# A change to a kernel

A Trainium2 kernel in raw Bass. Each change is traced through the code before it is run; then its result is given, and at the end why.

## The inputs

From the reference program:

~~~python
kernel_name = 'mk_flamingo_gated_d1_seqx_r8_9343a5'
~~~

The reference program's inputs, by name, type and shape:

~~~text
x: float32 [8, 128, 512]
ctx_4096: float32 [8, 128, 512]
mask_BxSxS2_ff1: float32 [8, 128, 128]
g_xattn: float32 [1]
g_ffn: float32 [1]
L0_xattn_wq: float32 [512, 4096]
L0_xattn_wk: float32 [512, 1024]
L0_xattn_wv: float32 [512, 1024]
L0_xattn_wo: float32 [4096, 512]
L0_ffn_W_gate: float32 [1376, 512]
L0_ffn_W_up: float32 [1376, 512]
L0_ffn_W_down: float32 [512, 1376]
~~~

## The kernel

This version passes the check below.

~~~python
from contextlib import ExitStack
import concourse.bass as bass
from concourse import mybir
P = 128
F32 = mybir.dt.float32
F32R = mybir.dt.float32r
ALU = mybir.AluOpType
ACT = mybir.ActivationFunctionType
AX_X = mybir.AxisListType.X
LN_EPS = 1e-5
MASKED = -1e9
NO_BOUND = 3e38
WARM = 8
RING = 8
def gated_cross_attention_block(
    nc: bass.Bass,
    x: bass.AP,
    ctx_t: bass.AP,
    mask: bass.AP,
    gates: bass.AP,
    wq: bass.AP,
    wk: bass.AP,
    wv: bass.AP,
    wo: bass.AP,
    w_ffn: bass.AP,
    rope: bass.AP,
    ident: bass.AP,
    out: bass.AP,
):
    B, S, DM = x.shape
    KC = DM // P
    G = wk.shape[0]
    HPG = wo.shape[1]
    FC = w_ffn.shape[0]
    HALF = B // 2
    ROWS = HALF * S
    UNITS = G * B
    PAIRS = G // 2
    STEPS = 2 * FC
    assert S == P and ROWS == 512 and DM == 512 and HPG == 4 and B == 8 and G == 8
    rope_order = [(0, 0, 0), (0, 1, 0)]
    rope_order += [(0, half, 1 + h) for half in range(2) for h in range(HPG)]
    rope_order += [(g, half, j) for g in range(1, G) for half in range(2) for j in range(1 + HPG)]
    rope_no = {unit: n for n, unit in enumerate(rope_order)}
    def rope_units(g, b):
        if g + 1 == G:
            return []
        half, h = b // HALF, b % HALF
        units = [(g + 1, half, 0)] if h == 0 else []
        return units + [(g + 1, half, 1 + h)]
    def late_weights(g, b):
        if b == 0 and g + 1 < G:
            return [("q", g + 1, 3)]
        if b in (1, 2) and g % 2 == 0 and g // 2 + 1 < PAIRS:
            return [("v", g // 2 + 1, b - 1)]
        if b >= 5 and g + 2 < G:
            return ([("k", g + 2, 0)] if b == 5 else []) + [("q", g + 2, b - 5)]
        if 1 <= b <= 5 and g == G - 1:
            return [[("gate", 0, 0), ("up", 0, 0), ("gate", 1, 0), ("up", 1, 0), ("down", 0, 0)][b - 1]]
        return []
    def step_weights(t):
        blocks = [("down", t + 1, 0)] if t + 1 < STEPS else []
        return blocks + ([("gate", t + 2, 0), ("up", t + 2, 0)] if t + 2 < STEPS else [])
    blocks = [("v", 0, 0), ("v", 0, 1), ("k", 0, 0)] + [("q", 0, h) for h in range(HPG)]
    blocks += [("o", 0, h) for h in range(HPG)] + [("k", 1, 0)] + [("q", 1, h) for h in range(3)]
    for g in range(G):
        if g >= 1:
            blocks += [("o", g, h) for h in range(HPG)]
        for b in range(B):
            blocks += late_weights(g, b)
    for t in range(STEPS):
        blocks += step_weights(t)
    block_no = {blk: n for n, blk in enumerate(blocks)}
    assert len(block_no) == len(blocks)
    dve_blocks = [("v", 0, 0), ("v", 0, 1), ("k", 0, 0)] + [("o", g, h) for g in (0, G - 1) for h in range(HPG)]
    pool_blocks = [blk for blk in blocks if blk not in dve_blocks]
    with ExitStack() as ctx:
        def sb(name, shape, dt=F32):
            return ctx.enter_context(nc.sbuf_tensor(name, shape, dt))
        def sem(name):
            return ctx.enter_context(nc.semaphore(name))
        xn_hi = sb("xn_hi", [P, 2, KC, ROWS], F32R)
        xn_lo = sb("xn_lo", [P, 2, KC, ROWS], F32R)
        c_hi = sb("c_hi", [P, 2, KC, ROWS], F32R)
        c_lo = sb("c_lo", [P, 2, KC, ROWS], F32R)
        wq_hi = sb("wq_hi", [P, HPG, KC * P], F32R)
        wq_lo = sb("wq_lo", [P, HPG, KC * P], F32R)
        wk_hi = sb("wk_hi", [P, KC * P], F32R)
        wk_lo = sb("wk_lo", [P, KC * P], F32R)
        wv_hi = sb("wv_hi", [P, KC, 2 * P], F32R)
        wv_lo = sb("wv_lo", [P, KC, 2 * P], F32R)
        wo_hi = sb("wo_hi", [P, HPG, DM], F32R)
        wo_lo = sb("wo_lo", [P, HPG, DM], F32R)
        v_hi = sb("v_hi", [P, B, 2 * P], F32R)
        v_lo = sb("v_lo", [P, B, 2 * P], F32R)
        pt_hi = sb("pt_hi", [P, HPG * P], F32R)
        pt_lo = sb("pt_lo", [P, HPG * P], F32R)
        ot_hi = sb("ot_hi", [P, 2, HPG * P], F32R)
        ot_lo = sb("ot_lo", [P, 2, HPG * P], F32R)
        acc = sb("acc", [P, B, DM])
        raw = sb("raw", [P, RING, DM])
        q_rot = sb("q_rot", [P, 2, HPG, ROWS])
        k_rot = sb("k_rot", [P, 2, ROWS])
        bound = sb("bound", [P, B, S])
        tables = sb("tables", [P, 4, P])
        cos_q, sin_q, cos_k, sin_k = (tables[:, n, :] for n in range(4))
        idn = sb("idn", [P, P])
        swap = sb("swap", [P, 2, ROWS])
        rope_c = sb("rope_c", [P, 2, ROWS])
        rope_s = sb("rope_s", [P, 2, ROWS])
        prob = sb("prob", [P, 3, HPG, P])
        nmax = sb("nmax", [P, 2, HPG])
        rsum = sb("rsum", [P, 2, HPG])
        rinv = sb("rinv", [P, 2, HPG])
        stats = sb("stats", [P, B, 6])
        meanvar = sb("meanvar", [P, B, 2])
        vareps = sb("vareps", [P, B])
        rstd = sb("rstd", [P, B])
        minus_mean = sb("minus_mean", [P, B])
        shift = sb("shift", [P, B])
        minus_half = sb("minus_half", [P, B])
        gate_in = sb("gate_in", [P, 2])
        gate_tanh = sb("gate_tanh", [P, 2])
        rows_first = prob[:, 0:2, :, :].rearrange("p n h k -> p n (h k)")
        rows_last = q_rot[:, 0, 0:2, :]
        bank = [ctx.enter_context(nc.psum_tensor(f"bank{n}", [P, 512], F32)) for n in range(8)]
        ps_rope = [bank[0], bank[1]]
        ps_v_first = [bank[2], bank[7], bank[5], bank[6]]
        ps_v = bank[2]
        ps_s = [bank[3], bank[7]]
        ps_pt, ps_o, ps_wo = bank[4], bank[5], bank[6]
        ps_x_first = [bank[4], bank[3]]
        ps_x_last = [bank[0], bank[1], bank[0], bank[1], bank[3], bank[4], bank[7], bank[2]]
        ps_gate = [bank[0], bank[1]]
        ps_up = [bank[2], bank[7]]
        ps_y = [bank[5], bank[6], bank[3], bank[4]]
        FW = 3 * DM
        flat_hi = c_hi[:, :, :, :].rearrange("p a k r -> p (a k r)")
        flat_lo = c_lo[:, :, :, :].rearrange("p a k r -> p (a k r)")
        fw_hi = [flat_hi[:, n * FW:(n + 1) * FW] for n in range(2)]
        fw_lo = [flat_lo[:, n * FW:(n + 1) * FW] for n in range(2)]
        silu = [rope_c[:, n, :] for n in range(2)]
        hid = [prob[:, n, :, :].rearrange("p h k -> p (h k)") for n in range(2)]
        hid_hi = [ot_hi[:, n, :] for n in range(2)]
        hid_lo = [ot_lo[:, n, :] for n in range(2)]
        ident_in, tables_in, mask_in, gates_in = sem("ident_in"), sem("tables_in"), sem("mask_in"), sem("gates_in")
        x_in = [sem(f"x_in{b}") for b in range(B)]
        c_in = [sem(f"c_in{b}") for b in range(B)]
        w_in = [sem(f"w_in{n}") for n in range(RING)]
        out_stored = sem("out_stored")
        w_hi_ok, w_lo_ok, w_lo_dve_ok = sem("w_hi_ok"), sem("w_lo_ok"), sem("w_lo_dve_ok")
        c_hi_ok, c_lo_ok, c_lo_dve_ok = sem("c_hi_ok"), sem("c_lo_ok"), sem("c_lo_dve_ok")
        ln_stats, ln_aggr, ln_var, ln_rstd, ln_shift, ln_rows = (
            sem(n) for n in ("ln_stats", "ln_aggr", "ln_var", "ln_rstd", "ln_shift", "ln_rows"))
        half_ok = sem("half_ok")
        xt_done, xn_hi_ok, xn_lo_ok = sem("xt_done"), sem("xn_hi_ok"), sem("xn_lo_ok")
        bound_cmp, bound_ok, tanh_ok = sem("bound_cmp"), sem("bound_ok"), sem("tanh_ok")
        rope_done, swap_ok, cos_ok, sin_ok, rot_ok = (
            sem(n) for n in ("rope_done", "swap_ok", "cos_ok", "sin_ok", "rot_ok"))
        v_done, v_hi_ok, v_lo_ok = sem("v_done"), sem("v_hi_ok"), sem("v_lo_ok")
        s_done, s_bound_ok, s_max_ok, exp_ok, rinv_ok, prob_ok = (
            sem(n) for n in ("s_done", "s_bound_ok", "s_max_ok", "exp_ok", "rinv_ok", "prob_ok"))
        pt_done, pt_hi_ok, pt_lo_ok = sem("pt_done"), sem("pt_hi_ok"), sem("pt_lo_ok")
        o_done, ot_hi_ok, ot_lo_ok = sem("o_done"), sem("ot_hi_ok"), sem("ot_lo_ok")
        wo_done, acc_ok = sem("wo_done"), sem("acc_ok")
        gate_done, up_done, dn_done = sem("gate_done"), sem("up_done"), sem("dn_done")
        silu_ok, hid_ok, hid_hi_ok, hid_lo_ok, y_done, y_ok = (
            sem(n) for n in ("silu_ok", "hid_ok", "hid_hi_ok", "hid_lo_ok", "y_done", "y_ok"))
        C_DVE = (0, 2, 5)
        C_POOL = tuple(b for b in range(B) if b not in C_DVE)
        def f32(ap):
            return ap.bitcast(F32)
        def part(t, b):
            return t[:, b // HALF, :, (b % HALF) * P:(b % HALF + 1) * P]
        def c_raw(b):
            return q_rot[:, b // HALF, b % HALF, :]
        def chunks(ap):
            return ap.rearrange("p (k r) -> p k r", k=KC)
        def heads(ap):
            return ap.rearrange("p (h r) -> p h r", h=HPG)
        def over_heads(ap):
            return ap.unsqueeze(1).broadcast_to([P, HPG, P])
        def rotated(unit):
            g, half, j = unit
            return k_rot[:, half, :] if j == 0 else q_rot[:, half, j - 1, :]
        def v_cols(g):
            return slice((g % 2) * P, (g % 2 + 1) * P)
        def weight(blk, hi):
            kind, n, m = blk
            if kind == "q":
                return (wq_hi if hi else wq_lo)[:, m, :]
            if kind == "k":
                return (wk_hi if hi else wk_lo)[:, :]
            if kind == "v":
                return (wv_hi if hi else wv_lo)[:, 2 * m:2 * m + 2, :].rearrange("p k r -> p (k r)")
            if kind == "o":
                return (wo_hi if hi else wo_lo)[:, m, :]
            at = ("gate", "up", "down").index(kind) * DM
            return (fw_hi if hi else fw_lo)[n % 2][:, at:at + DM]
        def weight_split(blk):
            if blk in dve_blocks:
                return w_lo_dve_ok, dve_blocks.index(blk) + 1
            return w_lo_ok, pool_blocks.index(blk) + 1
        block = ctx.enter_context(nc.Block())
        @block.sync
        def _(sp):
            def load_c(b):
                sp.dma_start(c_raw(b), ctx_t[b].rearrange("p k r -> p (k r)")).then_inc(c_in[b], 16)
            def load_x(b):
                sp.dma_start(acc[:, b, :], x[b]).then_inc(x_in[b], 16)
            def load_w(blk):
                n = block_no[blk]
                kind, i, m = blk
                if n >= RING:
                    sp.wait_ge(*weight_split(blocks[n - RING]))
                if kind == "q":
                    of = wq[i, m]
                elif kind == "k":
                    of = wk[i]
                elif kind == "v":
                    of = wv[i, m]
                elif kind == "o":
                    of = wo[i, m]
                else:
                    of = w_ffn[i % FC, ("gate", "up", "down").index(kind)]
                sp.dma_start(raw[:, n % RING, :], of).then_inc(w_in[n % RING], 16)
            def store(b):
                sp.wait_ge(y_ok, b + 1)
                sp.dma_start(out[b], acc[:, b, :]).then_inc(out_stored, 16)
            sp.dma_start(idn[:, :], ident).then_inc(ident_in, 16)
            load_c(0)
            load_w(("v", 0, 0))
            load_w(("v", 0, 1))
            for b in range(1, HALF):
                load_c(b)
            load_w(("k", 0, 0))
            for b in range(HALF):
                load_x(b)
            for b in range(HALF, B):
                load_c(b)
            sp.dma_start(tables[:, :, :], rope.rearrange("n p r -> p n r")).then_inc(tables_in, 16)
            for h in range(HPG):
                load_w(("q", 0, h))
            for b in range(HALF, B):
                load_x(b)
            sp.dma_start(bound[:, :, :], mask).then_inc(mask_in, 16)
            sp.dma_start(gate_in[:, :], gates).then_inc(gates_in, 16)
            for h in range(HPG):
                load_w(("o", 0, h))
            load_w(("k", 1, 0))
            for h in range(3):
                load_w(("q", 1, h))
            for g in range(G):
                if g >= 1:
                    for h in range(HPG):
                        load_w(("o", g, h))
                for b in range(B):
                    for blk in late_weights(g, b):
                        load_w(blk)
            for t in range(STEPS):
                for blk in step_weights(t):
                    load_w(blk)
                if t == FC + 1:
                    for b in range(HALF):
                        store(b)
            for b in range(HALF, B):
                store(b)
            sp.wait_ge(out_stored, 16 * B)
        @block.tensor
        def _(pe):
            def product(out_ps, lhs, rhs, first=True, last=True):
                (lh, ll), (rh, rl) = lhs, rhs
                pe.matmul(out_ps, lh, rh, start=first, stop=False)
                pe.matmul(out_ps, lh, rl, start=False, stop=False)
                return pe.matmul(out_ps, ll, rh, start=False, stop=last)
            def weights_ready(blk):
                pe.wait_ge(*weight_split(blk))
            def context_ready(b):
                if b in C_DVE:
                    pe.wait_ge(c_lo_dve_ok, C_DVE.index(b) + 1)
                else:
                    pe.wait_ge(c_lo_ok, C_POOL.index(b) + 1)
            def keep_clock(products):
                for _ in range(products):
                    pe.matmul(bank[3][:, 0:P], idn[:, :], idn[:, :], start=True, stop=True)
            def transpose_x(b, rows, ps):
                for k in range(KC):
                    mm = pe.transpose(ps[:, k * P:(k + 1) * P], rows[:, b % 2, k * P:(k + 1) * P], idn[:, :])
                mm.then_inc(xt_done, 1)
            def first_transpose_x(b):
                pe.wait_ge(ln_rows, b + 1)
                if b >= 2:
                    pe.wait_ge(xn_lo_ok, b - 1)
                transpose_x(b, rows_first, ps_x_first[b % 2])
            def last_transpose_x(b):
                pe.wait_ge(ln_rows, B + b + 1)
                if b in (2, 3):
                    pe.wait_ge(xn_lo_ok, B + b - 1)
                elif b in (6, 7):
                    pe.wait_ge(hid_ok, b - 4)
                transpose_x(b, rows_last, ps_x_last[b])
            def project_v(pair, b):
                n = pair * B + b
                if pair == 0:
                    context_ready(b)
                    weights_ready(("v", 0, 1))
                    if b >= 4:
                        pe.wait_ge(v_lo_ok, b - 3)
                    ps = ps_v_first[b % 4]
                else:
                    weights_ready(("v", pair, 1))
                    pe.wait_ge(v_lo_ok, n)
                    ps = ps_v
                for k in range(KC):
                    mm = product(ps[:, 0:2 * P], (part(c_hi, b)[:, k, :], part(c_lo, b)[:, k, :]),
                                 (wv_hi[:, k, :], wv_lo[:, k, :]), k == 0, k == KC - 1)
                mm.then_inc(v_done, 1)
            def project_rope(unit):
                g, half, j = unit
                n = rope_no[unit]
                if n >= 2:
                    pe.wait_ge(cos_ok, n - 1)
                if j == 0:
                    weights_ready(("k", g, 0))
                    w, act = (wk_hi[:, :], wk_lo[:, :]), (c_hi, c_lo)
                else:
                    weights_ready(("q", g, j - 1))
                    w, act = (wq_hi[:, j - 1, :], wq_lo[:, j - 1, :]), (xn_hi, xn_lo)
                for k in range(KC):
                    c = slice(k * P, (k + 1) * P)
                    mm = product(ps_rope[n % 2][:, :], (w[0][:, c], w[1][:, c]),
                                 (act[0][:, half, k, :], act[1][:, half, k, :]), k == 0, k == KC - 1)
                mm.then_inc(rope_done, 1)
            def scores(u):
                g, b = u // B, u % B
                half, r = b // HALF, slice((b % HALF) * P, (b % HALF + 1) * P)
                pe.wait_ge(rot_ok, rope_no[(g, half, HPG)] + 1)
                if u >= 2:
                    pe.wait_ge(exp_ok, u - 1)
                for h in range(HPG):
                    mm = pe.matmul(ps_s[u % 2][:, h * P:(h + 1) * P], q_rot[:, half, h, r], k_rot[:, half, r],
                                   start=True, stop=True)
                mm.then_inc(s_done, 1)
            def spread_probs(u):
                pe.wait_ge(prob_ok, u + 1)
                if u >= 1:
                    pe.wait_ge(pt_lo_ok, u)
                for h in range(HPG):
                    mm = pe.transpose(ps_pt[:, h * P:(h + 1) * P], prob[:, u % 3, h, :], idn[:, :])
                mm.then_inc(pt_done, 1)
            def weigh_values(u):
                g, b = u // B, u % B
                pe.wait_ge(pt_lo_ok, u + 1)
                pe.wait_ge(v_lo_ok, g // 2 * B + b + 1)
                if u >= 1:
                    pe.wait_ge(ot_lo_ok, u)
                product(ps_o[:, :], (v_hi[:, b, v_cols(g)], v_lo[:, b, v_cols(g)]),
                        (pt_hi[:, :], pt_lo[:, :])).then_inc(o_done, 1)
            def project_out(u):
                pe.wait_ge(ot_lo_ok, u + 1)
                if u >= 1:
                    pe.wait_ge(acc_ok, u)
                for h in range(HPG):
                    weights_ready(("o", u // B, h))
                    c = slice(h * P, (h + 1) * P)
                    product(ps_wo[:, :], (ot_hi[:, u % 2, c], ot_lo[:, u % 2, c]), (wo_hi[:, h, :], wo_lo[:, h, :]),
                            h == 0, h == HPG - 1).then_inc(wo_done, 1)
            def gate_or_up(t, kind, ps, done):
                weights_ready((kind, t, 0))
                half, at = t // FC, ("gate", "up").index(kind) * DM
                for k in range(KC):
                    c = slice(at + k * P, at + (k + 1) * P)
                    mm = product(ps[:, :], (fw_hi[t % 2][:, c], fw_lo[t % 2][:, c]),
                                 (xn_hi[:, half, k, :], xn_lo[:, half, k, :]), k == 0, k == KC - 1)
                mm.then_inc(done, 1)
            def gate(t):
                if t == 0 or t == FC:
                    pe.wait_ge(xn_lo_ok, B + HALF * (t // FC + 1))
                if t >= 2:
                    pe.wait_ge(silu_ok, t - 1)
                gate_or_up(t, "gate", ps_gate[t % 2], gate_done)
            def up(t):
                if t in (3, 4):
                    pe.wait_ge(xn_lo_ok, B + t + 4)
                elif t >= 2:
                    pe.wait_ge(hid_ok, t - 1)
                gate_or_up(t, "up", ps_up[t % 2], up_done)
            def down(t):
                first, last = t % FC == 0, t % FC == FC - 1
                pe.wait_ge(hid_lo_ok, t + 1)
                weights_ready(("down", t, 0))
                if t == FC:
                    pe.wait_ge(y_ok, HALF)
                for r in range(HALF):
                    if t == 0 and r == 1:
                        pe.wait_ge(acc_ok, UNITS)
                    if t == 0 and r >= 2:
                        pe.wait_ge(xn_lo_ok, B + r + 3)
                    c = slice(r * P, (r + 1) * P)
                    mm = product(ps_y[r][:, :], (hid_hi[t % 2][:, c], hid_lo[t % 2][:, c]),
                                 (fw_hi[t % 2][:, 2 * DM:], fw_lo[t % 2][:, 2 * DM:]), first, last)
                    if last:
                        mm.then_inc(y_done, 1)
                    elif r == HALF - 1:
                        mm.then_inc(dn_done, 1)
            pe.wait_ge(ident_in, 16)
            keep_clock(WARM)
            for b in range(4):
                project_v(0, b)
            project_rope((0, 0, 0))
            project_v(0, 4)
            project_v(0, 5)
            first_transpose_x(0)
            first_transpose_x(1)
            project_v(0, 6)
            project_v(0, 7)
            first_transpose_x(2)
            first_transpose_x(3)
            project_rope((0, 1, 0))
            pe.wait_ge(xn_lo_ok, HALF)
            project_rope((0, 0, 1))
            first_transpose_x(4)
            first_transpose_x(5)
            project_rope((0, 0, 2))
            first_transpose_x(6)
            first_transpose_x(7)
            project_rope((0, 0, 3))
            project_rope((0, 0, 4))
            pe.wait_ge(xn_lo_ok, B)
            project_rope((0, 1, 1))
            project_rope((0, 1, 2))
            pe.wait_ge(bound_ok, 1)
            scores(0)
            scores(1)
            project_rope((0, 1, 3))
            project_rope((0, 1, 4))
            scores(2)
            spread_probs(0)
            scores(3)
            for g in range(G):
                for b in range(B):
                    u = g * B + b
                    units = rope_units(g, b)
                    if u == 0:
                        project_rope(units[0])
                        weigh_values(0)
                        spread_probs(1)
                        project_rope(units[1])
                        continue
                    weigh_values(u)
                    if u + 1 < UNITS:
                        spread_probs(u + 1)
                    project_out(u - 1)
                    if u + 3 < UNITS:
                        scores(u + 3)
                    if g % 2 == 1 and g // 2 + 1 < PAIRS:
                        project_v(g // 2 + 1, b)
                    for unit in units:
                        project_rope(unit)
                    if g == G - 1 and 2 <= b <= 5:
                        last_transpose_x(b - 2)
                    if g == G - 1 and b == 6:
                        gate(0)
                    if g == G - 1 and b == 7:
                        up(0)
            project_out(UNITS - 1)
            gate(1)
            last_transpose_x(4)
            up(1)
            last_transpose_x(5)
            down(0)
            for t in range(1, STEPS):
                if t + 1 < STEPS:
                    gate(t + 1)
                    up(t + 1)
                if t <= 2:
                    last_transpose_x(t + 5)
                down(t)
        @block.scalar
        def _(act):
            def split_c(b):
                act.wait_ge(c_in[b], 16)
                act.activation(part(c_hi, b), chunks(c_raw(b)), ACT.Copy).then_inc(c_hi_ok, 1)
            def split_w(blk):
                n = block_no[blk]
                kind, i, m = blk
                act.wait_ge(w_in[n % RING], 16 * (n // RING + 1))
                if kind == "v" and i >= 1:
                    act.wait_ge(v_done, i * B)
                elif kind == "k" and i >= 1:
                    act.wait_ge(rope_done, rope_no[(i - 1, 1, 0)] + 1)
                elif kind == "q" and i >= 1:
                    act.wait_ge(rope_done, rope_no[(i - 1, 1, 1 + m)] + 1)
                elif kind == "o" and i >= 1:
                    act.wait_ge(wo_done, (i * B - 1) * HPG + m + 1)
                elif kind in ("gate", "up", "down") and i < 2:
                    act.wait_ge(rope_done, rope_no[(G - 1, 1, 0)] + 1)
                elif kind == "gate":
                    act.wait_ge(gate_done, i - 1)
                elif kind == "up":
                    act.wait_ge(up_done, i - 1)
                elif kind == "down":
                    if i - 2 == FC - 1:
                        act.wait_ge(y_done, HALF)
                    else:
                        act.wait_ge(dn_done, i - 1 if i - 2 < FC - 1 else i - 2)
                act.activation(weight(blk, True), raw[:, n % RING, :], ACT.Copy).then_inc(w_hi_ok, 1)
            def take_xn(b, total, ps):
                act.wait_ge(xt_done, total + 1)
                act.activation(part(xn_hi, b), chunks(ps[:, :]), ACT.Copy).then_inc(xn_hi_ok, 1)
            def first_row(b):
                act.wait_ge(ln_shift, b // HALF + 1)
                if b >= 2:
                    act.wait_ge(xt_done, b - 1)
                act.activation(rows_first[:, b % 2, :], acc[:, b, :], ACT.Identity,
                               bias=shift[:, b:b + 1], scale=rstd[:, b:b + 1]).then_inc(ln_rows, 1)
            def last_row(b):
                act.wait_ge(ln_shift, 2 + b + 1)
                if b >= 2:
                    act.wait_ge(xt_done, B + b - 1)
                act.activation(rows_last[:, b % 2, :], acc[:, b, :], ACT.Identity,
                               bias=shift[:, b:b + 1], scale=rstd[:, b:b + 1]).then_inc(ln_rows, 1)
            def first_xn(b):
                take_xn(b, b, ps_x_first[b % 2])
            def last_xn(b):
                take_xn(b, B + b, ps_x_last[b])
            def swap_halves(unit):
                n = rope_no[unit]
                ps = ps_rope[n % 2]
                act.wait_ge(rope_done, n + 1)
                if n >= 2:
                    act.wait_ge(sin_ok, n - 1)
                act.activation(swap[0:P // 2, n % 2, :], ps[P // 2:P, :], ACT.Copy)
                act.activation(swap[P // 2:P, n % 2, :], ps[0:P // 2, :], ACT.Copy).then_inc(swap_ok, 1)
            def take_v(pair, b):
                n = pair * B + b
                ps = ps_v_first[b % 4] if pair == 0 else ps_v
                act.wait_ge(v_done, n + 1)
                act.activation(v_hi[:, b, :], ps[:, 0:2 * P], ACT.Copy).then_inc(v_hi_ok, 1)
            def exponentials(u):
                act.wait_ge(s_max_ok, u + 1)
                for h in range(HPG):
                    e = act.activation(prob[:, u % 3, h, :], ps_s[u % 2][:, h * P:(h + 1) * P], ACT.Exp,
                                       bias=nmax[:, u % 2, h:h + 1], scale=-1.0, accum_out=rsum[:, u % 2, h:h + 1])
                e.then_inc(exp_ok, 1)
            def take_probs(u):
                act.wait_ge(pt_done, u + 1)
                act.activation(pt_hi[:, :], ps_pt[:, :], ACT.Copy).then_inc(pt_hi_ok, 1)
            def take_outputs(u):
                act.wait_ge(o_done, u + 1)
                act.activation(ot_hi[:, u % 2, :], ps_o[:, :], ACT.Copy).then_inc(ot_hi_ok, 1)
            split_c(0)
            split_w(("v", 0, 0))
            split_w(("v", 0, 1))
            split_c(1)
            split_c(2)
            split_c(3)
            split_w(("k", 0, 0))
            take_v(0, 0)
            take_v(0, 1)
            split_c(4)
            take_v(0, 2)
            split_c(5)
            take_v(0, 3)
            split_c(6)
            split_c(7)
            first_row(0)
            first_row(1)
            swap_halves((0, 0, 0))
            split_w(("q", 0, 0))
            take_v(0, 4)
            take_v(0, 5)
            first_xn(0)
            first_xn(1)
            first_row(2)
            first_row(3)
            split_w(("q", 0, 1))
            take_v(0, 6)
            take_v(0, 7)
            first_xn(2)
            first_xn(3)
            first_row(4)
            first_row(5)
            swap_halves((0, 1, 0))
            split_w(("q", 0, 2))
            split_w(("q", 0, 3))
            first_xn(4)
            first_xn(5)
            first_row(6)
            first_row(7)
            swap_halves((0, 0, 1))
            act.wait_ge(gates_in, 16)
            act.activation(gate_tanh[:, :], gate_in[:, :], ACT.Tanh).then_inc(tanh_ok, 1)
            first_xn(6)
            first_xn(7)
            swap_halves((0, 0, 2))
            act.wait_ge(bound_cmp, 1)
            act.activation(bound[:, :, :], bound[:, :, :], ACT.Copy, scale=-NO_BOUND, bias=-MASKED).then_inc(bound_ok, 1)
            swap_halves((0, 0, 3))
            split_w(("o", 0, 0))
            split_w(("o", 0, 1))
            swap_halves((0, 0, 4))
            split_w(("o", 0, 2))
            swap_halves((0, 1, 1))
            split_w(("o", 0, 3))
            exponentials(0)
            swap_halves((0, 1, 2))
            exponentials(1)
            split_w(("k", 1, 0))
            swap_halves((0, 1, 3))
            split_w(("q", 1, 0))
            take_probs(0)
            exponentials(2)
            swap_halves((0, 1, 4))
            exponentials(3)
            for g in range(G):
                for b in range(B):
                    u = g * B + b
                    units = rope_units(g, b)
                    if u == 0:
                        swap_halves(units[0])
                        take_outputs(0)
                        take_probs(1)
                        split_w(("q", 1, 1))
                        split_w(("q", 1, 2))
                        swap_halves(units[1])
                    else:
                        take_outputs(u)
                        if u + 1 < UNITS:
                            take_probs(u + 1)
                        if b == 0:
                            for h in range(HPG):
                                split_w(("o", g, h))
                        if g % 2 == 1 and g // 2 + 1 < PAIRS:
                            take_v(g // 2 + 1, b)
                        if g == G - 1 and 2 <= b <= 5:
                            last_row(b - 2)
                        if u + 3 < UNITS:
                            exponentials(u + 3)
                        for unit in units:
                            swap_halves(unit)
                    for blk in late_weights(g, b):
                        split_w(blk)
                    if g == G - 1 and 2 <= b <= 5:
                        last_xn(b - 2)
            for t in range(STEPS):
                if t == 0:
                    last_row(4)
                    last_row(5)
                act.wait_ge(gate_done, t + 1)
                act.activation(silu[t % 2], ps_gate[t % 2][:, :], ACT.Silu).then_inc(silu_ok, 1)
                if t + 1 < STEPS:
                    split_w(("down", t + 1, 0))
                act.wait_ge(hid_ok, t + 1)
                act.activation(hid_hi[t % 2][:, :], hid[t % 2], ACT.Copy).then_inc(hid_hi_ok, 1)
                if t == 0:
                    last_xn(4)
                    last_xn(5)
                    last_row(6)
                    last_row(7)
                if t in (1, 2):
                    last_xn(t + 5)
                if t + 2 < STEPS:
                    split_w(("gate", t + 2, 0))
                    split_w(("up", t + 2, 0))
        @block.vector
        def _(dve):
            def sub(out_lo, whole, hi):
                return dve.tensor_tensor(out_lo, whole, f32(hi), ALU.subtract)
            def split_c(b):
                dve.wait_ge(c_hi_ok, b + 1)
                sub(part(c_lo, b), chunks(c_raw(b)), part(c_hi, b)).then_inc(c_lo_dve_ok, 1)
            def split_w(blk):
                n = block_no[blk]
                dve.wait_ge(w_hi_ok, n + 1)
                sub(weight(blk, False), raw[:, n % RING, :], weight(blk, True)).then_inc(w_lo_dve_ok, 1)
            def ln_stat(b, total):
                if total < B:
                    dve.wait_ge(x_in[b], 16)
                else:
                    dve.wait_ge(acc_ok, UNITS - B + b + 1)
                dve.bn_stats(stats[:, b, :], acc[:, b, :]).then_inc(ln_stats, 1)
            def ln_moments(b, total):
                dve.wait_ge(ln_stats, total + 1)
                dve.bn_aggr(meanvar[:, b, :], stats[:, b, :]).then_inc(ln_aggr, 1)
            def ln_add_eps(b0, b1, aggregated):
                dve.wait_ge(ln_aggr, aggregated)
                dve.tensor_scalar(minus_mean[:, b0:b1], meanvar[:, b0:b1, 0], -1.0, None, ALU.mult)
                dve.tensor_scalar(vareps[:, b0:b1], meanvar[:, b0:b1, 1], LN_EPS, None, ALU.add).then_inc(ln_var, 1)
            def ln_last(b):
                ln_stat(b, B + b)
                ln_moments(b, B + b)
                ln_add_eps(b, b + 1, B + b + 1)
            def split_xn(b, total, ps):
                dve.wait_ge(xn_hi_ok, total + 1)
                sub(part(xn_lo, b), chunks(ps[:, :]), part(xn_hi, b)).then_inc(xn_lo_ok, 1)
            def first_xn(b):
                split_xn(b, b, ps_x_first[b % 2])
            def last_xn(b):
                split_xn(b, B + b, ps_x_last[b])
            def rope_cos(unit):
                n = rope_no[unit]
                dve.wait_ge(swap_ok, n + 1)
                if n >= 2:
                    dve.wait_ge(rot_ok, n - 1)
                dve.tensor_tensor(heads(rope_c[:, n % 2, :]), heads(ps_rope[n % 2][:, :]),
                                  over_heads(cos_k if unit[2] == 0 else cos_q), ALU.mult).then_inc(cos_ok, 1)
            def rope_sin(unit):
                n = rope_no[unit]
                dve.tensor_tensor(heads(rope_s[:, n % 2, :]), heads(swap[:, n % 2, :]),
                                  over_heads(sin_k if unit[2] == 0 else sin_q), ALU.mult).then_inc(sin_ok, 1)
            def rotate(unit):
                rope_cos(unit)
                rope_sin(unit)
            def split_v(pair, b):
                n = pair * B + b
                ps = ps_v_first[b % 4] if pair == 0 else ps_v
                dve.wait_ge(v_hi_ok, n + 1)
                sub(v_lo[:, b, :], ps[:, 0:2 * P], v_hi[:, b, :]).then_inc(v_lo_ok, 1)
            def row_max(u):
                ps = ps_s[u % 2]
                dve.wait_ge(s_done, u + 1)
                dve.tensor_tensor(heads(ps[:, :]), heads(ps[:, :]), over_heads(bound[:, u % B, :]),
                                  ALU.max).then_inc(s_bound_ok, 1)
                dve.wait_ge(s_bound_ok, u + 1)
                dve.tensor_reduce(nmax[:, u % 2, :], heads(ps[:, :]), AX_X, ALU.min).then_inc(s_max_ok, 1)
            def invert_sums(u):
                dve.wait_ge(exp_ok, u + 1)
                dve.reciprocal(rinv[:, u % 2, :], rsum[:, u % 2, :]).then_inc(rinv_ok, 1)
            def split_probs(u):
                dve.wait_ge(pt_hi_ok, u + 1)
                sub(pt_lo[:, :], ps_pt[:, :], pt_hi[:, :]).then_inc(pt_lo_ok, 1)
            def split_outputs(u):
                dve.wait_ge(ot_hi_ok, u + 1)
                sub(ot_lo[:, u % 2, :], ps_o[:, :], ot_hi[:, u % 2, :]).then_inc(ot_lo_ok, 1)
            def add_out(u):
                dve.wait_ge(wo_done, HPG * (u + 1))
                b = u % B
                dve.scalar_tensor_tensor(out=acc[:, b, :], in0=ps_wo[:, :], scalar=gate_tanh[:, 0:1],
                                         in1=acc[:, b, :], op0=ALU.mult, op1=ALU.add).then_inc(acc_ok, 1)
            split_c(0)
            split_w(("v", 0, 0))
            split_w(("v", 0, 1))
            split_c(2)
            split_w(("k", 0, 0))
            split_v(0, 0)
            ln_stat(0, 0)
            split_v(0, 1)
            ln_stat(1, 1)
            ln_stat(2, 2)
            split_v(0, 2)
            ln_stat(3, 3)
            for b in range(HALF):
                ln_moments(b, b)
            ln_add_eps(0, HALF, HALF)
            split_c(5)
            split_v(0, 3)
            dve.wait_ge(tables_in, 16)
            rotate((0, 0, 0))
            split_v(0, 4)
            split_v(0, 5)
            first_xn(0)
            first_xn(1)
            for b in range(HALF, B):
                ln_stat(b, b)
            for b in range(HALF, B):
                ln_moments(b, b)
            ln_add_eps(HALF, B, B)
            split_v(0, 6)
            split_v(0, 7)
            first_xn(2)
            first_xn(3)
            rotate((0, 1, 0))
            first_xn(4)
            first_xn(5)
            rotate((0, 0, 1))
            first_xn(6)
            first_xn(7)
            rotate((0, 0, 2))
            dve.wait_ge(mask_in, 16)
            dve.tensor_scalar(bound[:, :, :], bound[:, :, :], 0.0, None, ALU.not_equal).then_inc(bound_cmp, 1)
            rotate((0, 0, 3))
            split_w(("o", 0, 0))
            split_w(("o", 0, 1))
            rotate((0, 0, 4))
            split_w(("o", 0, 2))
            dve.wait_ge(bound_ok, 1)
            dve.wait_ge(tanh_ok, 1)
            rotate((0, 1, 1))
            split_w(("o", 0, 3))
            row_max(0)
            row_max(1)
            rope_cos((0, 1, 2))
            invert_sums(0)
            rope_sin((0, 1, 2))
            invert_sums(1)
            rotate((0, 1, 3))
            split_probs(0)
            row_max(2)
            rotate((0, 1, 4))
            invert_sums(2)
            row_max(3)
            for g in range(G):
                for b in range(B):
                    u = g * B + b
                    units = rope_units(g, b)
                    if u == 0:
                        rotate(units[0])
                        invert_sums(3)
                        split_outputs(0)
                        split_probs(1)
                        rotate(units[1])
                        continue
                    split_outputs(u)
                    if u + 1 < UNITS:
                        split_probs(u + 1)
                    add_out(u - 1)
                    if g == G - 1 and b == 0:
                        for h in range(HPG):
                            split_w(("o", g, h))
                    if g % 2 == 1 and g // 2 + 1 < PAIRS:
                        split_v(g // 2 + 1, b)
                    if u + 3 < UNITS:
                        row_max(u + 3)
                    if units:
                        rope_cos(units[0])
                    if g == G - 1 and 1 <= b <= HALF:
                        ln_last(b - 1)
                    if u + 3 < UNITS:
                        invert_sums(u + 3)
                    if units:
                        rope_sin(units[0])
                    for unit in units[1:]:
                        rotate(unit)
                    if g == G - 1 and 2 <= b <= 5:
                        last_xn(b - 2)
                    if g == G - 1 and b > HALF:
                        ln_last(b - 1)
            add_out(UNITS - 1)
            ln_last(B - 1)
            for t in range(STEPS):
                dve.wait_ge(silu_ok, t + 1)
                dve.wait_ge(up_done, t + 1)
                dve.tensor_tensor(hid[t % 2], ps_up[t % 2][:, :], silu[t % 2], ALU.mult).then_inc(hid_ok, 1)
                dve.wait_ge(hid_hi_ok, t + 1)
                sub(hid_lo[t % 2][:, :], hid[t % 2], hid_hi[t % 2][:, :]).then_inc(hid_lo_ok, 1)
                if t == 0:
                    last_xn(4)
                    last_xn(5)
                if t in (1, 2):
                    last_xn(t + 5)
                if t % FC == FC - 1:
                    for r in range(HALF):
                        b = t // FC * HALF + r
                        dve.wait_ge(y_done, b + 1)
                        dve.scalar_tensor_tensor(out=acc[:, b, :], in0=ps_y[r][:, :], scalar=gate_tanh[:, 1:2],
                                                 in1=acc[:, b, :], op0=ALU.mult, op1=ALU.add).then_inc(y_ok, 1)
        @block.gpsimd
        def _(pool):
            def sub(out_lo, whole, hi):
                return pool.tensor_tensor(out_lo, whole, f32(hi), ALU.subtract)
            def split_c(b):
                pool.wait_ge(c_hi_ok, b + 1)
                sub(part(c_lo, b), chunks(c_raw(b)), part(c_hi, b)).then_inc(c_lo_ok, 1)
            def split_w(blk):
                n = block_no[blk]
                pool.wait_ge(w_hi_ok, n + 1)
                sub(weight(blk, False), raw[:, n % RING, :], weight(blk, True)).then_inc(w_lo_ok, 1)
            def ln_scale(b0, b1, count):
                pool.wait_ge(ln_var, count)
                pool.tensor_tensor(rstd[:, b0:b1], vareps[:, b0:b1], minus_half[:, b0:b1],
                                   ALU.pow).then_inc(ln_rstd, 1)
                pool.wait_ge(ln_rstd, count)
                pool.tensor_tensor(shift[:, b0:b1], minus_mean[:, b0:b1], rstd[:, b0:b1],
                                   ALU.mult).then_inc(ln_shift, 1)
            def ln_last(b):
                ln_scale(b, b + 1, 2 + b + 1)
            def rotate(unit):
                n = rope_no[unit]
                pool.wait_ge(cos_ok, n + 1)
                pool.wait_ge(sin_ok, n + 1)
                pool.tensor_tensor(rotated(unit), rope_c[:, n % 2, :], rope_s[:, n % 2, :], ALU.add).then_inc(rot_ok, 1)
            def normalise(u):
                pool.wait_ge(rinv_ok, u + 1)
                p4 = prob[:, u % 3, :, :]
                pool.tensor_tensor(p4, p4, rinv[:, u % 2, :].unsqueeze(2).broadcast_to([P, HPG, P]),
                                   ALU.mult).then_inc(prob_ok, 1)
            pool.memset(minus_half[:, :], -0.5).then_inc(half_ok, 1)
            pool.wait_ge(half_ok, 1)
            split_c(1)
            split_c(3)
            split_c(4)
            ln_scale(0, HALF, 1)
            split_c(6)
            split_c(7)
            rotate((0, 0, 0))
            split_w(("q", 0, 0))
            split_w(("q", 0, 1))
            ln_scale(HALF, B, 2)
            rotate((0, 1, 0))
            split_w(("q", 0, 2))
            split_w(("q", 0, 3))
            for h in range(HPG):
                rotate((0, 0, 1 + h))
            rotate((0, 1, 1))
            normalise(0)
            rotate((0, 1, 2))
            normalise(1)
            split_w(("k", 1, 0))
            rotate((0, 1, 3))
            split_w(("q", 1, 0))
            normalise(2)
            rotate((0, 1, 4))
            normalise(3)
            for g in range(G):
                for b in range(B):
                    u = g * B + b
                    units = rope_units(g, b)
                    if u == 0:
                        rotate(units[0])
                        split_w(("q", 1, 1))
                        split_w(("q", 1, 2))
                        units = units[1:]
                    elif b == 0 and g + 1 < G:
                        for h in range(HPG):
                            split_w(("o", g, h))
                    if 4 <= u + 3 < UNITS:
                        normalise(u + 3)
                    for unit in units:
                        rotate(unit)
                    for blk in late_weights(g, b):
                        split_w(blk)
                    if g == G - 1 and b >= 1:
                        ln_last(b - 1)
            ln_last(B - 1)
            for t in range(STEPS):
                for blk in step_weights(t):
                    split_w(blk)
def rope_tables(n_rows, dim, np):
    inv_freq = 1.0 / np.float32(10000.0) ** (np.arange(0, dim, 2, dtype=np.float32) / np.float32(dim))
    ang = np.arange(n_rows, dtype=np.float32)[:, None] * inv_freq[None, :].astype(np.float32)
    cos, sin = np.cos(ang), np.sin(ang)
    cos = np.concatenate([cos, cos], axis=1)
    sin = np.concatenate([-sin, sin], axis=1)
    by = -1.0 / np.sqrt(np.float64(dim))
    return np.stack([cos.T * by, sin.T * by, cos.T, sin.T]).astype(np.float32)
def kernel(x, ctx_4096, mask_BxSxS2_ff1, g_xattn, g_ffn, L0_xattn_wq, L0_xattn_wk, L0_xattn_wv, L0_xattn_wo,
           L0_ffn_W_gate, L0_ffn_W_up, L0_ffn_W_down):
    import numpy as np
    import concourse.bacc as bacc
    from concourse.bass_utils import run_bass_kernel_spmd
    x, c, mask, g_x, g_f, wq, wk, wv, wo, w_gate, w_up, w_down = (
        np.asarray(a) for a in (x, ctx_4096, mask_BxSxS2_ff1, g_xattn, g_ffn, L0_xattn_wq, L0_xattn_wk,
                                L0_xattn_wv, L0_xattn_wo, L0_ffn_W_gate, L0_ffn_W_up, L0_ffn_W_down))
    B, S, DM = x.shape
    KC, G = DM // P, wk.shape[1] // P
    HPG = wq.shape[1] // (G * P)
    F = w_gate.shape[0]
    FC = -(-F // P)
    pad = FC * P - F
    def kcols(w, heads):
        return w.reshape(KC, P, G, heads, P).transpose(2, 3, 1, 0, 4).reshape(G, heads, P, KC * P)
    def chunked(w):
        return np.pad(w, ((0, pad), (0, 0))).reshape(FC, P, KC, P).transpose(0, 3, 2, 1).reshape(FC, P, KC * P)
    wv_pairs = wv.reshape(2, KC // 2, P, G // 2, 2 * P).transpose(3, 0, 2, 1, 4).reshape(G // 2, 2, P, KC * P)
    down = np.pad(w_down.T, ((0, pad), (0, 0))).reshape(FC, P, DM)
    gates = np.empty((P, 2), x.dtype)
    gates[:, 0], gates[:, 1] = g_x[0], g_f[0]
    arrays = {
        "x": x,
        "ctx_t": c.reshape(B, S, KC, P).transpose(0, 3, 2, 1),
        "mask": mask.transpose(1, 0, 2),
        "gates": gates,
        "wq": kcols(wq, HPG),
        "wk": kcols(wk, 1)[:, 0],
        "wv": wv_pairs,
        "wo": wo.reshape(G, HPG, P, DM),
        "w_ffn": np.stack([chunked(w_gate), chunked(w_up), down], axis=1),
        "rope": rope_tables(S, P, np),
        "ident": np.eye(P, dtype=np.float32),
    }
    arrays = {f"in_{n}": np.ascontiguousarray(a) for n, a in arrays.items()}
    nc = bacc.Bacc("TRN2", target_bir_lowering=False, num_devices=1, dynamic_dma_scratch_size=1024)
    ins = [nc.dram_tensor(n, a.shape, mybir.dt.from_np(a.dtype), kind="ExternalInput").ap() for n, a in arrays.items()]
    out = nc.dram_tensor("out_0", (B, S, DM), F32, kind="ExternalOutput").ap()
    gated_cross_attention_block(nc, *ins, out)
    r = run_bass_kernel_spmd(nc, [arrays], core_ids=[0])
    return r.results[0]["out_0"]
~~~

## The check

Each version is built for the chip and then run in the instruction-level simulator with its race detector on. The run must end, and the outputs must be finite and agree with the reference within bounds. A version can fail by a data race, a semaphore race, a deadlock, NaN or inf, wrong values, a read of memory that it has not written, or a refusal by the build. The simulator fills memory that was never written with NaN and refuses most reads of bytes that still belong to an earlier tile. The race detector takes semaphore waits and drains, with what follows from them, as order. Queue order serves between TensorE's matmuls and transposes, except in the row-tile case below; on another engine it does not order a compute instruction's write after an earlier compute instruction's read, whatever the distance. It also counts as data races, when nothing orders them, two engines on one PSUM bank and 32-partition quadrant, reads included; two matmuls from different row tiles of one tiling mode into one bank and quadrant; and two Pool instructions in which different Q7 cores both read or both write the same 16 partitions, the cores being counted from each operand's start partition. A wait on an engine's compute instruction covers its earlier compute instructions. Most reads of SBUF or PSUM bytes last written under another tensor's name are refused, padding included.

## Change 1, to the kernel above

~~~diff
--- before.py
+++ after.py
@@ -109,9 +109,9 @@
         rope_c = sb("rope_c", [P, 2, ROWS])
         rope_s = sb("rope_s", [P, 2, ROWS])
         prob = sb("prob", [P, 3, HPG, P])
-        nmax = sb("nmax", [P, 2, HPG])
-        rsum = sb("rsum", [P, 2, HPG])
-        rinv = sb("rinv", [P, 2, HPG])
+        nmax = sb("nmax", [P, 4, HPG])
+        rsum = sb("rsum", [P, 4, HPG])
+        rinv = sb("rinv", [P, 4, HPG])
         stats = sb("stats", [P, B, 6])
         meanvar = sb("meanvar", [P, B, 2])
         vareps = sb("vareps", [P, B])
@@ -541,7 +541,7 @@
                 act.wait_ge(s_max_ok, u + 1)
                 for h in range(HPG):
                     e = act.activation(prob[:, u % 3, h, :], ps_s[u % 2][:, h * P:(h + 1) * P], ACT.Exp,
-                                       bias=nmax[:, u % 2, h:h + 1], scale=-1.0, accum_out=rsum[:, u % 2, h:h + 1])
+                                       bias=nmax[:, u % 4, h:h + 1], scale=-1.0, accum_out=rsum[:, u % 4, h:h + 1])
                 e.then_inc(exp_ok, 1)
             def take_probs(u):
                 act.wait_ge(pt_done, u + 1)
@@ -591,11 +591,11 @@
             swap_halves((0, 0, 1))
             act.wait_ge(gates_in, 16)
             act.activation(gate_tanh[:, :], gate_in[:, :], ACT.Tanh).then_inc(tanh_ok, 1)
+            act.wait_ge(bound_cmp, 1)
+            act.activation(bound[:, :, :], bound[:, :, :], ACT.Copy, scale=-NO_BOUND, bias=-MASKED).then_inc(bound_ok, 1)
             first_xn(6)
             first_xn(7)
             swap_halves((0, 0, 2))
-            act.wait_ge(bound_cmp, 1)
-            act.activation(bound[:, :, :], bound[:, :, :], ACT.Copy, scale=-NO_BOUND, bias=-MASKED).then_inc(bound_ok, 1)
             swap_halves((0, 0, 3))
             split_w(("o", 0, 0))
             split_w(("o", 0, 1))
@@ -603,15 +603,15 @@
             split_w(("o", 0, 2))
             swap_halves((0, 1, 1))
             split_w(("o", 0, 3))
+            swap_halves((0, 1, 2))
             exponentials(0)
-            swap_halves((0, 1, 2))
             exponentials(1)
             split_w(("k", 1, 0))
             swap_halves((0, 1, 3))
             split_w(("q", 1, 0))
+            swap_halves((0, 1, 4))
             take_probs(0)
             exponentials(2)
-            swap_halves((0, 1, 4))
             exponentials(3)
             for g in range(G):
                 for b in range(B):
@@ -723,10 +723,10 @@
                 dve.tensor_tensor(heads(ps[:, :]), heads(ps[:, :]), over_heads(bound[:, u % B, :]),
                                   ALU.max).then_inc(s_bound_ok, 1)
                 dve.wait_ge(s_bound_ok, u + 1)
-                dve.tensor_reduce(nmax[:, u % 2, :], heads(ps[:, :]), AX_X, ALU.min).then_inc(s_max_ok, 1)
+                dve.tensor_reduce(nmax[:, u % 4, :], heads(ps[:, :]), AX_X, ALU.min).then_inc(s_max_ok, 1)
             def invert_sums(u):
                 dve.wait_ge(exp_ok, u + 1)
-                dve.reciprocal(rinv[:, u % 2, :], rsum[:, u % 2, :]).then_inc(rinv_ok, 1)
+                dve.reciprocal(rinv[:, u % 4, :], rsum[:, u % 4, :]).then_inc(rinv_ok, 1)
             def split_probs(u):
                 dve.wait_ge(pt_hi_ok, u + 1)
                 sub(pt_lo[:, :], ps_pt[:, :], pt_hi[:, :]).then_inc(pt_lo_ok, 1)
@@ -770,6 +770,8 @@
             split_v(0, 7)
             first_xn(2)
             first_xn(3)
+            dve.wait_ge(mask_in, 16)
+            dve.tensor_scalar(bound[:, :, :], bound[:, :, :], 0.0, None, ALU.not_equal).then_inc(bound_cmp, 1)
             rotate((0, 1, 0))
             first_xn(4)
             first_xn(5)
@@ -777,8 +779,6 @@
             first_xn(6)
             first_xn(7)
             rotate((0, 0, 2))
-            dve.wait_ge(mask_in, 16)
-            dve.tensor_scalar(bound[:, :, :], bound[:, :, :], 0.0, None, ALU.not_equal).then_inc(bound_cmp, 1)
             rotate((0, 0, 3))
             split_w(("o", 0, 0))
             split_w(("o", 0, 1))
@@ -795,18 +795,18 @@
             rope_sin((0, 1, 2))
             invert_sums(1)
             rotate((0, 1, 3))
+            row_max(2)
             split_probs(0)
-            row_max(2)
+            row_max(3)
             rotate((0, 1, 4))
             invert_sums(2)
-            row_max(3)
+            invert_sums(3)
             for g in range(G):
                 for b in range(B):
                     u = g * B + b
                     units = rope_units(g, b)
                     if u == 0:
                         rotate(units[0])
-                        invert_sums(3)
                         split_outputs(0)
                         split_probs(1)
                         rotate(units[1])
@@ -883,7 +883,7 @@
             def normalise(u):
                 pool.wait_ge(rinv_ok, u + 1)
                 p4 = prob[:, u % 3, :, :]
-                pool.tensor_tensor(p4, p4, rinv[:, u % 2, :].unsqueeze(2).broadcast_to([P, HPG, P]),
+                pool.tensor_tensor(p4, p4, rinv[:, u % 4, :].unsqueeze(2).broadcast_to([P, HPG, P]),
                                    ALU.mult).then_inc(prob_ok, 1)
             pool.memset(minus_half[:, :], -0.5).then_inc(half_ok, 1)
             pool.wait_ge(half_ok, 1)
@@ -909,8 +909,8 @@
             split_w(("k", 1, 0))
             rotate((0, 1, 3))
             split_w(("q", 1, 0))
+            rotate((0, 1, 4))
             normalise(2)
-            rotate((0, 1, 4))
             normalise(3)
             for g in range(G):
                 for b in range(B):
~~~

### Trace

1. The hunks, in order.
   - `nmax`, `rsum` and `rinv` grow from 2 to 4 slots.
   - `exponentials` indexes `nmax` and `rsum` by `u % 4`.
   - ACT: the `bound` activation moves ahead of `first_xn(6)` (`bound_cmp`, `bound_ok`).
   - ACT: `swap_halves((0, 1, 2))` moves ahead of `exponentials(0)`, and `swap_halves((0, 1, 4))` ahead of `take_probs(0)`.
   - DVE: `row_max` and `invert_sums` index by `u % 4`.
   - DVE: the `not_equal` on `bound` moves ahead of `rotate((0, 1, 0))`.
   - DVE: `row_max(2)` moves ahead of `split_probs(0)`, `row_max(3)` ahead of `rotate((0, 1, 4))`, and `invert_sums(3)` out of the loop.
   - Pool: `normalise` indexes by `u % 4`, and `rotate((0, 1, 4))` moves ahead of `normalise(2)`.

2. Space and index agreement. Three buffers each go from 32 to 64 bytes per partition, 96 bytes more. The total is 217600 for the arrays through `prob`, plus 192 + 192 + 64 + 160 + 16 = 218224 bytes. The 224 KiB partition is 229376 bytes, less the 1024 set by `dynamic_dma_scratch_size`; about 10 KB remains. Every use of the three names takes `u % 4`: reduce output, Exp bias, `accum_out`, both reciprocal operands, and the Pool broadcast. For u = 63 all use slot 3, so no reader meets an unwritten slot.

3. Is a `nmax` slot reused too early? `row_max(4)` writes slot 0, last read by `exponentials(0)`. It waits `s_done` 5, and `scores(4)` waits `exp_ok` 3, which covers it. At u = 63, `scores(63)` waits `exp_ok` 62, beyond `exponentials(59)`. Closed.

4. Is `rsum` overwritten under a reader? `exponentials(4)` writes slot 0 after `s_max_ok` 5. `row_max(4)` runs in trip u = 1, after `invert_sums(0)` through `(3)` on DVE, and a wait on its increment covers them. In later trips `row_max(u+3)` follows `invert_sums(u+2)`. Closed.

5. Is `rinv` overwritten under Pool? `invert_sums(4)` writes slot 0, read by `normalise(0)`. It waits `exp_ok` 5, and `exponentials(4)` follows `take_probs(2)` on ACT. That waited `pt_done` 3, which needs `prob_ok` 3 and so covers `normalise(0)`. In a middle trip `exponentials(u+3)` follows `take_probs(u+1)`, again past `normalise(u-1)`. Closed.

6. Can the moved compare hang DVE? It waits `mask_in` 16. On SP the mask load follows x and context loads and the q blocks, numbered 3 to 6; `load_w` waits only from n = 8. SP therefore reaches the mask load without any wait. The DVE instructions before it depend on nothing that ACT does after the new `bound_cmp` wait: the last of them, `first_xn(3)`, needs `xn_hi_ok` 4, which ACT raises before `first_row(4)`. ACT's own wait sits after `swap_halves((0, 0, 1))`, which needs `rope_done` 3, with no need for `bound_ok`. No cycle forms.

7. Does the early `bound_ok` lose coverage that someone used? Formerly it came after ACT's `first_xn(7)` and the swap for rope 3. On PE, `scores(0)` writes bank 3, last read by `first_xn(7)` on ACT and DVE. PE has already waited `xn_lo_ok` 8, whose DVE instruction waited `xn_hi_ok` 8; both reads are covered. `scores(1)` writes bank 7, last read for v of b = 5; DVE's `split_v(0, 5)` precedes its `first_xn(7)`, and it waited on ACT's read. On DVE, the waits for `bound_ok` and `tanh_ok` still stand before `row_max(0)`, which is the first read of the finished `bound`. On ACT, the earlier `bound_cmp` covers less of DVE, but the swap for rope 4 waits `sin_ok` 3 itself, and the one for 5 waits 4. Closed.

8. Prologue counts. Ropes `(0, 1, 1..4)` are numbers 6 to 9. The ACT order is now swap 6, swap 7, exp 0, exp 1, swap 8, swap 9, `take_probs(0)`, exp 2, exp 3. Swap 7 needs `rope_done` 8 and `sin_ok` 6. PE issues rope 7 before its `bound_ok` wait and needs `cos_ok` 6; both come from DVE's rotate 5. So ACT reaches exp 0, whose `s_max_ok` 1 comes from `row_max(0)`, before cosine 7. Swap 8 needs `rope_done` 9 and `sin_ok` 7, from rotate 6. PE's rope 8 follows scores 0 and 1, whose `rot_ok` 6 is Pool's rotate 5. Swap 9 needs `rope_done` 10 (PE waits `cos_ok` 8) and `sin_ok` 8. DVE's cosine 7 waits swap 7, already issued, and sine 7 follows `invert_sums(0)`, needing only exp 0. This part advances.

9. Does `row_max(3)` before rotate 9 close a cycle? It needs `s_done` 4. PE runs `scores(2)`, `spread_probs(0)`, `scores(3)`; these need `exp_ok` 1, `prob_ok` 1 and `exp_ok` 2. Exp 0 and 1 are already past, and `normalise(0)` needs `rinv_ok` 1, earlier on DVE. Pool reaches it after rotate 6. DVE's `split_probs(0)` waits ACT's `take_probs(0)`, which follows swap 9 and needs `pt_done` 1, already attainable. Rotate 9 then needs `swap_ok` 10 and `rot_ok` 8, Pool's rotate 7. None depends on rotate 9.

10. Pool now runs rotate 9 before `normalise(2)`. DVE issues cosine and sine 9 before `invert_sums(2)`, so the orders agree. `invert_sums(3)` needs `exp_ok` 4; ACT's exp 3 needs `s_max_ok` 4, already raised. DVE then reaches rotate 10, with `rot_ok` 9. PE's rope 10 needs `cos_ok` 9 and Pool's `split_w(("k", 1, 0))`, which comes before `rotate((0, 1, 3))`, so swap 10 follows. `split_probs(1)` has `prob_ok` 2 behind it. No hang.

11. Storage in the moved stretch. Exp 3 overwrites `prob` slot 0 after `take_probs(0)` waited `pt_done` 1, covering PE's read. Exp 0 and 1 overwrite `rows_first` after `first_xn(7)` waited `xt_done` 8. Swap 7 overwrites slot 1 after `sin_ok` 6. Rotate 9 writes `q_rot[:, 1, 3]`, where `c_raw(7)` lay; `cos_ok` 10 chains through rope 9 back to PE's `c_lo_ok` waits, covering Pool's and ACT's reads. `row_max(2)` and `(3)` touch banks 3 and 7 after `s_done`; PE's refills wait `exp_ok`, and exp reads wait `s_max_ok`. Banks 4 and 0/1 used alongside are separate banks, in line with the Trainium skill's PSUM page on guarding by bank and quadrant.

12. Weighing. The counts increase as before, each semaphore keeps its single incrementing engine, and arithmetic is unchanged. The riskiest new access is `row_max(3)` ahead of `rotate((0, 1, 4))`, closed by `scores(3)` waiting only `exp_ok` 2, with exp 1 ahead of swap 9 on ACT. The `bound` move is closed by the retained `dve.wait_ge(bound_ok, 1)`. The forecast is a pass.

Verdict before the run: it passes the check (chance of passing: 95 in 100).

### Result

The version passed the check.

## Why change 1 passed

A near version failed with a data race:

~~~text
RaceCondition: Single-core race (core 0)
WRITE(rinv) without proper synchronization with prior op READ(rinv) which is Pool instruction #29, but this WRITE is only synchronized with Pool instructions through #28.
Prior Instruction I-8337 :  PL TensorTensor wait:S[rinv_ok]>=2 out=[dt.float32@prob_set+512:[[1536, 128], [1, 512]]] in=[dt.float32@prob_set+512:[[1536, 128], [1, 512]], dt.float32@rinv_set+4:[[8, 128], [1, 4], [0, 128]]] op=AluOpType.mult  update:S[prob_ok]++1
Current Instruction I-7003 : DVE Reciprocal wait:S[exp_ok]>=4 out=[dt.float32@rinv_set+4:[[8, 128], [1, 4]]] in=[dt.float32@rsum_set+4:[[8, 128], [1, 4]]]  update:S[rinv_ok]++1
~~~

From that version to this one:

~~~diff
--- before.py
+++ after.py
@@ -110,7 +110,7 @@
         rope_s = sb("rope_s", [P, 2, ROWS])
         prob = sb("prob", [P, 3, HPG, P])
-        nmax = sb("nmax", [P, 2, HPG])
-        rsum = sb("rsum", [P, 2, HPG])
-        rinv = sb("rinv", [P, 2, HPG])
+        nmax = sb("nmax", [P, 4, HPG])
+        rsum = sb("rsum", [P, 4, HPG])
+        rinv = sb("rinv", [P, 4, HPG])
         stats = sb("stats", [P, B, 6])
         meanvar = sb("meanvar", [P, B, 2])
@@ -542,5 +542,5 @@
                 for h in range(HPG):
                     e = act.activation(prob[:, u % 3, h, :], ps_s[u % 2][:, h * P:(h + 1) * P], ACT.Exp,
-                                       bias=nmax[:, u % 2, h:h + 1], scale=-1.0, accum_out=rsum[:, u % 2, h:h + 1])
+                                       bias=nmax[:, u % 4, h:h + 1], scale=-1.0, accum_out=rsum[:, u % 4, h:h + 1])
                 e.then_inc(exp_ok, 1)
             def take_probs(u):
@@ -724,8 +724,8 @@
                                   ALU.max).then_inc(s_bound_ok, 1)
                 dve.wait_ge(s_bound_ok, u + 1)
-                dve.tensor_reduce(nmax[:, u % 2, :], heads(ps[:, :]), AX_X, ALU.min).then_inc(s_max_ok, 1)
+                dve.tensor_reduce(nmax[:, u % 4, :], heads(ps[:, :]), AX_X, ALU.min).then_inc(s_max_ok, 1)
             def invert_sums(u):
                 dve.wait_ge(exp_ok, u + 1)
-                dve.reciprocal(rinv[:, u % 2, :], rsum[:, u % 2, :]).then_inc(rinv_ok, 1)
+                dve.reciprocal(rinv[:, u % 4, :], rsum[:, u % 4, :]).then_inc(rinv_ok, 1)
             def split_probs(u):
                 dve.wait_ge(pt_hi_ok, u + 1)
@@ -884,5 +884,5 @@
                 pool.wait_ge(rinv_ok, u + 1)
                 p4 = prob[:, u % 3, :, :]
-                pool.tensor_tensor(p4, p4, rinv[:, u % 2, :].unsqueeze(2).broadcast_to([P, HPG, P]),
+                pool.tensor_tensor(p4, p4, rinv[:, u % 4, :].unsqueeze(2).broadcast_to([P, HPG, P]),
                                    ALU.mult).then_inc(prob_ok, 1)
             pool.memset(minus_half[:, :], -0.5).then_inc(half_ok, 1)
~~~

The easiest place to break was the moved `invert_sums(3)`. In the kernel before the change it followed `rotate(units[0])`, rope number 10, whose cosine waits `rot_ok` for 9. That is Pool's `rotate((0, 1, 3))`, issued after `normalise(1)`, so two `rinv` slots sufficed.

Now the last DVE wait on Pool before it is in `rotate((0, 1, 4))`, which waits `rot_ok` for 8. That is Pool's `rotate((0, 1, 2))`, just before `normalise(1)`. The near version kept `u % 2`, so reciprocal 3 wrote slot 1 while `normalise(1)` might still read it. The message names exactly this pair: the write at `rinv_set+4`, `exp_ok]>=4`, synchronized only through #28, against read #29.

`rinv = sb("rinv", [P, 4, HPG])` and `rinv[:, u % 4, :]` send reciprocal 3 to slot 3, not used before. Slot 0 returns at `invert_sums(4)`: its `exp_ok` wait for 5 reaches `exponentials(4)`, behind `take_probs(2)`, `pt_done` 3 and `prob_ok` 3, hence after `normalise(0)`. Later trips repeat this.

The deciding rule, from the check's text and the message, is that a write over a read by another engine needs a chain of waits to that read. The skill's architecture page likewise calls unsynchronized concurrent access a real hazard.

On a chip. No chip run of this version is shown, and a pass in the simulator leaves that open.

The trace in hindsight. The forecast was right. Step 5 decided it: `rinv` reuse at `invert_sums(4)` is ordered by `take_probs(2)`, `pt_done` 3 and `prob_ok` 3, and later trips keep that order. The recount agrees, including 218224 bytes and the `rot_ok` values of 8 and 9. Step 10 tested the moved `invert_sums(3)` only for a hang, and step 12 ranked `row_max(3)` as the riskiest access. Neither said that, with two slots, reciprocal 3 would race with `normalise(1)`, though the slot count that step 2 recorded removes the overlap. The pass settles the open hang questions of steps 6 and 8 to 10 for the simulator. No step rested on left-out lines.

To carry over. When an instruction that writes a rotating slot moves ahead of a rotation whose wait happened to cover the slot's last reader, recount which reader instruction the remaining waits reach. If they stop short, check that the slot count keeps the early write off that slot and that the next reuse has its own chain.
